# A change to a kernel

A Trainium2 kernel in raw Bass. Each change is traced through the code before it is run; then its result is given, and at the end why.

## The inputs

From the reference program:

~~~python
kernel_name = 'mk_adaln_ffn_d4_seqx_r8_746b77'
~~~

The reference program's inputs, by name, type and shape:

~~~text
x: float32 [64, 32, 512]
itok_B_8_3872: int32 [64]
itok_B_1_14: int32 [64]
itok_B_0_7: int32 [64]
itok_B_9_3973: int32 [64]
L0_cond_log_dt: float32 [32]
L0_cond_C: float32 [32, 64, 2]
L0_cond_log_A_real: float32 [32, 64]
L0_cond_A_imag: float32 [32, 64]
L0_cond_D: float32 [32]
L0_ffn_weight_fp8: float8_e4m3fn [512, 512]
L0_ffn_weight_scale: float32 [1]
L1_cond_weight: float32 [16, 512, 512]
L1_ffn_w1: float32 [1376, 512]
L1_ffn_w2: float32 [1376, 512]
L1_ffn_w3: float32 [512, 1376]
L2_cond_W: float32 [512, 512]
L2_cond_Wr: float32 [8, 512]
L2_cond_A: float32 [8, 16, 512]
L2_cond_B: float32 [8, 512, 16]
L2_ffn_Wq: float32 [64, 512]
L2_ffn_Wr: float32 [48, 64]
L2_ffn_aux_keys: float32 [128, 64]
L2_ffn_aux_values: float32 [128, 512]
L2_ffn_Wvd: float32 [32, 512]
L2_ffn_Wvu: float32 [512, 32]
L2_ffn_Wu1: float32 [128, 512]
L2_ffn_bu1: float32 [128]
L2_ffn_Wu2: float32 [1, 128]
L2_ffn_bu2: float32 [1]
L2_ffn_gate_w1: float32 []
L2_ffn_gate_bias: float32 []
L2_ffn_log_rel: float32 [128]
L3_cond_conv_w: float32 [1, 1, 5]
L3_ffn_W: float32 [512, 512]
L3_ffn_b: float32 [512]
L3_ffn_A: float32 [512, 32]
L3_ffn_Bmat: float32 [32, 512]
L3_ffn_LiMEs: float32 [8, 32]
~~~

## The kernel

This version passes the check below. Parts that the changes do not touch are left out, as marked.

~~~python
import numpy as np
import concourse.bass as bass
from concourse import mybir
from contextlib import ExitStack
f32 = mybir.dt.float32
f16 = mybir.dt.float16
bf16 = mybir.dt.bfloat16
i32 = mybir.dt.int32
u8 = mybir.dt.uint8
u16 = mybir.dt.uint16
ALU = mybir.AluOpType
ACT = mybir.ActivationFunctionType
AX = mybir.AxisListType
P = 128
NB, S, D = 64, 32, 512
TOK = NB * S
DC = D // P
TB = 4
TW = TOK // TB
NT = TW // P
TT = TOK // P
MODES = 64
LA, LC = 16, 32
PAD = P
KROW = PAD + D
GH = 2
HG = S // GH
ADAPT = 16
GB = 4
GX = 3
GA = 3
NGR = (NB + ADAPT * (GB - 1)) // GB
HID = 1376
HCH = [min(P, HID - P * c) for c in range((HID + P - 1) // P)]
NH = len(HCH)
E, R = 8, 16
BOT, RDIM, NSLOT, VB = 64, 48, 128, 32
RANK = 32
BLK = 64
HALF = 1408
SENT = 6
CMULT = LC + LA
ANCH = TOK // 2
NF4 = np.array([-1.0, -0.6961928009986877, -0.5250730514526367, -0.39491748809814453, -0.28444138169288635,
                -0.18477343022823334, -0.09105003625154495, 0.0, 0.07958029955625534, 0.16093020141124725,
                0.24611230194568634, 0.33791524171829224, 0.44070982933044434, 0.5626170039176941,
                0.7229568362236023, 1.0], np.float32)
BOUNDS = ((NF4[:-1] + NF4[1:]) * np.float32(0.5)).astype(np.float32)
STEPS = (NF4[1:] - NF4[:-1]).astype(np.float32)
STEEP = 2.0 ** 40
ROUND = float(1.5 * 2 ** 23)
LOG2E = float(np.log2(np.e))
LN2_HI = float(np.float32(0.693359375))
LN2_LO = float(np.log(2.0) - 0.693359375)
TWO_PI = 2 * np.pi
PI_A = float(np.float32(6.28125))
PI_B = float(np.float32(np.round((TWO_PI - 6.28125) * 2 ** 21) / 2 ** 21))
PI_C = float(np.float32(TWO_PI - 6.28125 - PI_B))
C_ID = 0
C_MUL = C_ID + P
C_IOTA = C_MUL + CMULT
C_L = C_IOTA + P
C_PCOL = C_L + DC
C_BND = C_PCOL + 1
C_COLS = C_BND + len(BOUNDS)
def constants():
    c = np.zeros((P, C_COLS), np.float32)
    c[:, C_ID:C_ID + P] = np.eye(P)
    c[:, C_MUL:C_MUL + CMULT] = np.concatenate([np.arange(LC), LC * np.arange(LA)])
    c[:, C_IOTA:C_IOTA + P] = np.arange(P)
    p = np.arange(P)[:, None]
    c[:, C_L:C_L + DC] = np.arange(DC) * P + p
    c[:, C_PCOL] = np.arange(P)
    c[:, C_BND:] = -BOUNDS * np.float32(STEEP)
    diag = (np.arange(NB)[:, None] == (np.arange(TOK) // S)[None, :]).astype(np.float32)
    return c, diag
def build(nc, A, out):
    ctx = ExitStack()
    with ctx:
        def sb(name, shape, dt=f32):
            return ctx.enter_context(nc.sbuf_tensor(name, shape, dt))
        ps = ctx.enter_context(nc.psum_tensor("ps", [P, 8, 512], f32))
        kpad = nc.dram_tensor("kpad", [S, KROW], f32, kind="Internal")
        xkeep = nc.dram_tensor("xkeep", [P, DC, TOK], f32, kind="Internal")
        X = sb("X", [P, DC, TOK])
        Yp = sb("Yp", [P, DC * TOK + GB * S])
        Up = sb("Up", [P, DC, TOK + (GB - 1) * S])
        yf = Yp[:, 0:DC * TOK]
        Y = yf.rearrange("p (c n) -> p c n", c=DC)
        uf = Up[:, :, :].rearrange("p c n -> p (c n)")
        uc = uf[:, 0:DC * TOK].rearrange("p (c n) -> p c n", c=DC)
        T = sb("T", [P, 2, GH, D])
# ... lines 93 to 97 left out
        def chunk(wf, c):
            return wf[:, c * DC * P:c * DC * P + DC * HCH[c]].rearrange("p (k h) -> p k h", k=DC)
        w3f = W3T[:, :, :].rearrange("p a b -> p (a b)")
        HL, HR = 64, HCH[-1] - 64
        wl0 = (NH - 1) * DC * P
        both = [wf[:, wl0 + o * 2 * HL:wl0 + (o + 1) * 2 * HL] for wf, o in ((w1f, 0), (w1f, 1), (w1f, 2), (w2f, 0))]
        rest = w2f[:, wl0 + 2 * HL:wl0 + 2 * HL + DC * 2 * HR].rearrange("p (k m h) -> p k m h", k=DC, m=2)
        cst = sb("cst", [P, C_COLS])
        ident = cst[:, C_ID:C_ID + P]
        ones = sb("ones", [P, P])
        raw = sb("raw", [P, 2, HALF])
# ... lines 109 to 113 left out
        NTR = LC + 2 * LA
        trig = w1f[:, 0:S * NTR].rearrange("p (h m) -> p h m", h=S)
        dec = w1f[:, S * NTR:S * (NTR + CMULT)].rearrange("p (h m) -> p h m", h=S)
        whole = w2f[:, 0:S * NTR].rearrange("p (h m) -> p h m", h=S)
        n0 = S * NTR
# ... lines 119 to 121 left out
        HQ = S // 4
        ksb = w2f[:, n0:n0 + HQ * LC].rearrange("p (h m) -> p h m", h=HQ)
        kdk = w2f[:, n0 + HQ * LC:n0 + 2 * HQ * LC].rearrange("p (h m) -> p h m", h=HQ)
        n0 += 2 * HQ * LC
        sm = w2f[:, n0:n0 + 32 * S].rearrange("p (k h) -> p k h", h=S)
        zpad = w3f[0:S, 5120:5120 + PAD]
        strips = [T[:, i, :, :] for i in range(2)] + [
            w3f[:, 2048 + i * GH * D:2048 + (i + 1) * GH * D].rearrange("p (k l) -> p k l", k=GH) for i in range(3)]
        NS = len(strips)
# ... lines 131 to 150 left out
        NWS, WSINC = 4, [16, 16, 32, 16]
        wd = w1f[:, (NH - 5) * DC * P:(NH - 1) * DC * P]
        wb = w2f[:, (NH - 5) * DC * P:(NH - 4) * DC * P]
        WS = [[wd[:, c * D:(c + 1) * D] for c in range(DC)], [w3f[:, DC * D + c * D:DC * D + (c + 1) * D] for c in range(DC)],
              [w3f[:, 2 * DC * D + c * D:2 * DC * D + (c + 1) * D] for c in range(DC - 1)] + [wb],
              [w3f[:, c * D:(c + 1) * D] for c in range(DC)]]
        NG = 4
# ... lines 158 to 192 left out
        UPS = ([(tb, c) for c in range(NH - 3) for tb in range(TB - 1)] +
# ... lines 194 to 196 left out
        PLAIN = [i for i, (tb, c) in enumerate(UPS) if c < NH - 1]
        U_FIRST = [1 + max(UPS.index((tb, c)) for c in range(NH)) for tb in range(TB - 1)]
        T_FIRST = TB * NH - 2
# ... lines 200 to 213 left out
        NP, KH, OH = TB // 2, (NH - 1) // 2, DC // 2
        PRODUCTS = [(kind, o) for kind in "1263754" for o in range(OH)]
        NPROD = len(PRODUCTS)
        H = slots
# ... lines 218 to 231 left out
        MIX, MIX_N = {}, 0
# ... lines 233 to 242 left out
        X_FIRST = min(UPS.index(n) for n in kept_x)
        free = [0]
        def cut(n, parts=P):
            a = free[0]
            free[0] += n
            assert free[0] <= DC * TOK
            return uf[0:parts, a:a + n]
        def tiles(n, k, parts=P):
            return cut(n * k, parts).rearrange("p (t k) -> p t k", t=n)
# ... lines 252 to 266 left out
        PR = w1f[:, 0:TT * NSLOT].rearrange("p (t k) -> p t k", t=TT)
        PT = w1f[:, 2048:4096]
        SL, ZA, YM = 0, RANK, 2 * RANK
# ... lines 270 to 284 left out
        G = yf[:, TOK:2 * TOK]
# ... lines 286 to 297 left out
        for n in """l_zq g_xs a_xs d_nrm m_ready m_used g_nrm d_xs p_w16 a_rk a_v2 p_rke a_kk g_pad d_wz p_va a_va p_lgt a_lgt l_l3 a_w16 d_w16 d_ak d_rmx g_x2 l_cst l_s4 l_s5 l_w0 l_u l_x l_len l_ids l_kpz l_kp0 l_kp1 l_kp2 l_kp3 l_dsk g_dsk d_kz l_keep l_back l_strip0 l_strip1 l_strip2 l_strip3 l_strip4 l_raw0 l_raw1 l_wa0 l_wa1 l_wa2 l_wa3 l_late l_prep l_l3w l_aim g_dec g_c p_c10 d_mix a_out1 a_up g_h
# ... lines 299 to 305 left out
            s[n] = ctx.enter_context(nc.semaphore(n))
        block = ctx.enter_context(nc.Block())
        UNITS = [(1, c) for c in range(NH)] + [(3, q) for q in range(4)]
        NU = len(UNITS)
        LEV = len(BOUNDS)
        PARTS = LEV * NU
        NCV, NF0, NAD = 10, 26, 50
        UP_A, UP_B = 21, 21
        BANKS0 = [4, 5, 0, 1, 2, 3]
        BANKS_ST = [3, 2, 5, 3]
        BANKS_AUX = [6, 7, 4, 5]
        BANKS3 = [2, 3, 6, 7, 4, 5, 0, 1]
        QB = np.cumsum([0] + [2 if k == 1 else (NH + 3) // 4 for k, _ in UNITS]).tolist()
        K_CONV = [min(max(g - 4, 0), NCV) for g in range(HG)]
        K_FFN0 = [NCV + min(2 * (n + 1), NF0) for n in range(TB * DC)]
        AD_LAST = K_FFN0[-1] + NAD
        K_AD = [K_FFN0[-1] + (a + 1) * NAD // ADAPT for a in range(ADAPT)]
        W12 = LEV * NH
        K_UP = [AD_LAST - (-(W12 - AD_LAST) * (n + 1) // UP_A) if n < UP_A else
# ... lines 325 to 327 left out
        def normed(eng, u):
            if u == 0:
                eng.wait_ge(s["g_nrm"], 1)
            else:
                eng.wait_ge(s["d_nrm"], u)
        QBANK = [6 + i % 2 if i < QB[2] else 4 + i % 4 for i in range(QB[NU])]
        def free_bank(i):
            return max([j + 1 for j in range(i) if QBANK[j] == QBANK[i]], default=0)
        def parts_of(K, i, first=0):
            return range(K[i - 1] if i else first, K[i])
        def units_between(a, b):
            return [u for u in range(NU) if a < LEV * (u + 1) <= b]
        def turns_ffn0(n):
            return units_between(K_FFN0[n - 3] if n >= 3 else 0, K_FFN0[n - 2]) if n >= 2 else []
        def turns_ad(a):
            return units_between(K_AD[a - 3] if a >= 3 else K_FFN0[-1], K_AD[a - 2]) if a >= 2 else []
        def turns_up(n):
            late = units_between(K_AD[-2], PARTS)
            at = {u: next(i for i in range(TB * NH) if K_UP[i] >= LEV * (u + 1)) + (1 if u >= NU - 2 else 2) for u in late}
            return [u for u in late if min(at[u], TB * NH - 1) == n]
        def unit_shape(u):
            return (HCH[UNITS[u][1]], 2 * D) if UNITS[u][0] == 1 else (P, HALF)
        def acc_of(u):
            return acc if u % 2 == 0 else tf if u >= 3 else acc_early
        def banks_before(u):
            return QB[u - 1] if u >= 2 else 0
# ... lines 354 to 380 left out
        def plain_to(n):
            return sum(i <= n for i in PLAIN)
        def product_done(eng, n):
            if plain_to(n):
                eng.wait_ge(s["g_h"], plain_to(n))
            if n + 1 - plain_to(n):
                eng.wait_ge(s["d_h"], n + 1 - plain_to(n))
        def done_step(p, kind, o):
            return NPROD * p + PRODUCTS.index((kind, o)) + 1
        def out_done(name, p, o):
            return 2 * OH * p + OH * ["M1", "C10"].index(name) + o + 1
        def tok(tb):
            return slice(tb * TW, (tb + 1) * TW)
        def tile(tb, t):
            return slice(tb * TW + t * P, tb * TW + (t + 1) * P)
        @block.sync
        def _(sp):
            halves = [slice(half * MODES, (half + 1) * MODES) for half in range(2)]
            sp.dma_start(sm[:, 0, :], A["log_dt"].partition_broadcast(P)).then_inc(s["l_s4"], 16)
            for r in halves:
                sp.dma_start(sm[r, 8, :], A["A_imag"]).then_inc(s["l_aim"], 16)
            sp.dma_start(cst[:, :], A["const"]).then_inc(s["l_cst"], 16)
            for i, r in enumerate(halves):
                sp.dma_start(sm[r, 3 + i, :], A["C_re"]).then_inc(s["l_s5"], 16)
                sp.dma_start(sm[r, 4 - i, :], A["C_im"]).then_inc(s["l_s5"], 16)
            sp.dma_start(leni[:, 0, :], A["len0"].partition_broadcast(P)).then_inc(s["l_len"], 16)
            sp.dma_start(leni[:, 1, :], A["len3"].partition_broadcast(P)).then_inc(s["l_len"], 16)
            sp.dma_start(w0u, A["w0"].bitcast(u8).rearrange("(c p) o -> p c o", p=P)).then_inc(s["l_w0"], 16)
            sp.dma_start(wsc[:, :], A["w0scale"].partition_broadcast(P)).then_inc(s["l_w0"], 16)
            sp.wait_ge(s["g_dsk"], 1)
            for q in range(4):
                sp.dma_start(sm[q * 32:q * 32 + 1, 5, 0:HQ], A["Dskip"][q * HQ:(q + 1) * HQ].rearrange("(a h) -> a h", a=1)
                             ).then_inc(s["l_dsk"], 16)
            for c in range(DC):
# ... lines 415 to 434 left out
            def load_x(tb):
                sp.dma_start(X[:, :, tok(tb)], A["xT"].rearrange("(c p) n -> p c n", p=P)[:, :, tok(tb)]).then_inc(s["l_x"], 16)
# ... lines 437 to 460 left out
            def keep(tb):
                sp.wait_ge(s["d_x1"], (tb + 1) * DC)
                sp.dma_start(xkeep.ap()[:, :, tok(tb)], X[:, :, tok(tb)]).then_inc(s["l_keep"], 16)
            def load_adapter(a):
                w = a % NWS
                if w == 2:
                    sp.dma_start(w3f[:, 2 * DC * D:2 * DC * D + (DC - 1) * D].rearrange("p (c o) -> p c o", c=DC - 1),
                                 A["wa"][a][0:(DC - 1) * P, :].rearrange("(c p) o -> p c o", p=P)).then_inc(s["l_wa2"], 16)
                    sp.dma_start(wb, A["wa"][a][(DC - 1) * P:, :]).then_inc(s["l_wa2"], 16)
                else:
                    dst = wd if w == 0 else w3f[:, DC * D:2 * DC * D] if w == 1 else w3f[:, 0:DC * D]
                    sp.dma_start(dst.rearrange("p (c o) -> p c o", c=DC),
                                 A["wa"][a].rearrange("(c p) o -> p c o", p=P)).then_inc(s[f"l_wa{w}"], 16)
# ... lines 474 to 525 left out
                sp.dma_start(zq[oc * RANK:(oc + 1) * RANK, :], zt[ZA:YM, :]).then_inc(s["l_zq"], 16)
            for n in range(TB * DC):
                tb, oc = n // DC, n % DC
                sp.wait_ge(s["d_o"], n + 1)
                sp.dma_start(out[oc * P:(oc + 1) * P, tok(tb)], results[n]).then_inc(s["l_out"], 16)
            sp.wait_ge(s["l_out"], 16 * TB * DC)
        @block.gpsimd
        def _(pool):
            nc.gpsimd.memset(sm[:, 5, :], 0.0).then_inc(s["g_dsk"], 1)
            nc.gpsimd.memset(kdk, 0.0).then_inc(s["g_dsk"], 1)
            pool.dma_start(idc_i[:, :], A["ids"].rearrange("(n a) -> n a", a=1)).then_inc(s["l_ids"], 16)
            pool.dma_start(idr_i[:, :], A["ids"].partition_broadcast(NB)).then_inc(s["l_ids"], 16)
            pool.wait_ge(s["l_cst"], 16)
            pool.wait_ge(s["d_ang"], 1)
            nc.gpsimd.tensor_tensor(dec, sm[:, 17, :].unsqueeze(2).to_broadcast([P, S, CMULT]),
                                    cst[:, C_MUL:C_MUL + CMULT].unsqueeze(1).to_broadcast([P, S, CMULT]),
                                    ALU.mult).then_inc(s["g_dec"], 1)
            pool.wait_ge(s["l_s5"], 64)
            pool.wait_ge(s["l_aim"], 32)
            pool.wait_ge(s["g_dec"], 1)
            nc.gpsimd.tensor_scalar(sm[MODES:P, 3, :], sm[MODES:P, 3, :], -1.0, None, ALU.mult).then_inc(s["g_c"], 1)
            pool.wait_ge(s["g_c"], 1)
            root = sm[:, 7:9, :]
            nc.gpsimd.tensor_tensor(sm[:, 20:22, :], sm[:, 3:4, :].to_broadcast([P, 2, S]), root, ALU.mult).then_inc(s["g_c"], 1)
            nc.gpsimd.tensor_tensor(sm[:, 22:24, :], sm[:, 4:5, :].to_broadcast([P, 2, S]), root, ALU.mult).then_inc(s["g_c"], 1)
            pool.wait_ge(s["g_c"], 3)
            nc.gpsimd.tensor_tensor(sm[:, 24, :], sm[:, 20, :], sm[:, 23, :], ALU.subtract).then_inc(s["g_c"], 1)
            nc.gpsimd.tensor_tensor(sm[:, 25, :], sm[:, 21, :], sm[:, 22, :], ALU.add).then_inc(s["g_c"], 1)
            for dst, src in ((l2r[:, :, :], A["wr"].rearrange("(c p) o -> p c o", p=P)), (rq48[:, :], A["wrq"]),
                             (akT[0:BOT, :], A["akT"]),
                             (akT[BOT:BOT + 1, :], A["log_rel"].partition_broadcast(1)),
                             (kk[BOT:BOT + 1, 0:NSLOT], A["log_rel"].partition_broadcast(1)),
                             (bu1[:, :], A["bu1"].rearrange("(n a) -> n a", a=1)), (wu2[:, :], A["wu2"]),
                             (gsc[:, 0:1], A["gate_w1"].partition_broadcast(P)),
                             (gsc[:, 1:2], A["gate_bias"].partition_broadcast(P)),
                             (gsc[:, 2:3], A["bu2"].partition_broadcast(P)),
                             (b3[:, :], A["b3"]), (b8[:, :], A["b3row"][0:E].partition_broadcast(P)),
                             (lim[:, :], A["lim"]), (limT[:, :], A["limT"]),
                             (cw[hi64, :], A["conv_w"].partition_broadcast(NB)),
                             (lc_i[hi64, :], A["len3"].rearrange("(n a) -> n a", a=1))):
                pool.dma_start(dst, src).then_inc(s["l_sml"], 16)
            for q in range(4):
                src = A["lang"][q]
                pool.dma_start(lan_i[q * S:(q + 1) * S, :], src.partition_broadcast(S)).then_inc(s["l_sml"], 16)
            pool.wait_ge(s["a_ang"], 4)
            nc.gpsimd.tensor_tensor(trig[:, :, 0:LC], trig[:, :, 0:LC], dec[:, :, 0:LC], ALU.mult).then_inc(s["g_dec"], 1)
            pool.wait_ge(s["l_dsk"], 64)
            pool.wait_ge(s["g_dsk"], 2)
            nc.gpsimd.tensor_copy(kdk[:, :, 0], sm[:, 5, 0:HQ]).then_inc(s["g_dsk"], 1)
            h, w = unit_shape(0)
            pool.wait_ge(s["d_rmx"], 1)
            r = raw[0:h, 0, 0:w].rearrange("p (n k) -> p n k", k=BLK)
            nc.gpsimd.tensor_tensor(r, r, rmax[0:h, 0:w // BLK].unsqueeze(2).to_broadcast([h, w // BLK, BLK]),
                                    ALU.mult).then_inc(s["g_nrm"], 1)
            pool.wait_ge(s["d_ord"], 1)
            g0 = GX + GA
            first = [pool.value_load(order[0:1, g0 + i:g0 + i + 1], min_val=0, max_val=NB - 1) for i in range(14)]
# ... lines 583 to 586 left out
            with pool.Fori((g0 + 14) // 4, NB // 4) as t:
                bs = [pool.value_load(order[0:1, bass.ds(t * 4 + i, 1)], min_val=0, max_val=NB - 1) for i in range(4)]
                for i, b in enumerate(bs):
                    pool.tensor_copy(Y[:, :, bass.ds(t * (4 * S) + i * S, S)], X[:, :, bass.ds(b * S, S)]).then_inc(s["g_xs"], 1)
            nc.gpsimd.memset(Yp[:, DC * TOK:], 0.0).then_inc(s["g_xs"], GB)
            for n in PLAIN:
                pool.wait_ge(s["a_up"], plain_to(n))
                nc.gpsimd.tensor_tensor(slots[UPS[n]], slots[UPS[n]], sg[n % 2], ALU.mult).then_inc(s["g_h"], 1)
            pool.wait_ge(s["l_back"], 16 * TB)
            for tb in range(TB - 2):
# ... lines 597 to 604 left out
            pool.wait_ge(s["p_down"], done_step(1, "5", OH - 1))
            nc.gpsimd.memset(wz[:, :, 2 * E:ZA], 0.0).then_inc(s["g_pad"], 1)
            for tb in range(TB):
                pool.wait_ge(s["a_c2"], tb + 1)
                pool.wait_ge(s["p_c2"], tb + 1)
                nc.gpsimd.tensor_tensor(X[:, :, tok(tb)], X[:, :, tok(tb)], Y[:, :, tok(tb)], ALU.add
                                        ).then_inc(s["g_xc"], 1)
            pool.wait_ge(s["d_mx"], 1)
            nc.gpsimd.partition_all_reduce(gm2, mx2, P, bass.bass_isa.ReduceOp.absmax).then_inc(s["g_mx"], 1)
        NSML = 16 * 20
        @block.scalar
        def _(act):
            for half in range(2):
                act.dma_start(sm[half * MODES:(half + 1) * MODES, 1, :], A["log_A_real"]).then_inc(s["l_s4"], 16)
            act.wait_ge(s["d_ang"], 2)
            turn1 = float(np.float32(2 * 3.1415925))
            nc.scalar.activation(sm[:, 11, :], sm[:, 10, :], ACT.Sin, scale=turn1).then_inc(s["a_ang"], 1)
            nc.scalar.activation(sm[:, 12, :], sm[:, 10, :], ACT.Sin, scale=turn1 / 2).then_inc(s["a_ang"], 1)
            act.wait_ge(s["d_ang"], 3)
            nc.scalar.activation(trig, whole, ACT.Sin, scale=-turn1).then_inc(s["a_ang"], 1)
            act.wait_ge(s["g_dec"], 1)
            nc.scalar.activation(dec, dec, ACT.Exp, scale=-1.0).then_inc(s["a_ang"], 1)
            def level(m):
                u, i = divmod(m, LEV)
                h, w = unit_shape(u)
                normed(act, u)
                if m >= 2:
                    act.wait_ge(s["m_used"], m - 1)
                nc.scalar.activation(above[0:h, m % 2, 0:w], raw[0:h, u % 2, 0:w], ACT.Relu,
                                     scale=STEEP, bias=cst[0:h, C_BND + i:C_BND + i + 1]).then_inc(s["m_ready"], 1)
            def evac_quant(u):
                for m, pairs in enumerate(quant_dests(u)):
                    act.wait_ge(s["p_qt"], QB[u] + m + 1)
                    for dst, src in pairs:
                        last = nc.scalar.activation(dst, src, ACT.Copy)
                    last.then_inc(s["a_qt"], 1)
            bounds = []
            for k in range(K_FFN0[-1]):
# ... lines 643 to 645 left out
                if k == NCV:
                    act.wait_ge(s["d_ord"], 1)
                if k >= NCV and len(bounds) <= ADAPT:
                    a = len(bounds)
                    bounds.append(act.value_load(order[0:1, NB + a:NB + a + 1], min_val=0, max_val=NGR))
            act.sem_inc(s["ad_out"], NG)
# ... lines 652 to 670 left out
            def layer1_out(p):
                for o in range(OH):
                    act.wait_ge(s["p_down"], done_step(p, "1", o))
                    if p:
                        act.wait_ge(s["d_mix"], MIX["U3", p - 1, o])
                    nc.scalar.activation(u1[o], ps[:, BANK1["1"] + o, :], ACT.Copy).then_inc(s["a_out1"], 1)
                for o in range(OH):
                    act.wait_ge(s["p_c10"], OH * p + o + 1)
                    if p:
                        act.wait_ge(s["d_mix"], MIX["T4", p])
                    nc.scalar.activation(fo[2 * p + 1][:, OH + o, :], ps[:, BANK1["c"] + o, :], ACT.Copy).then_inc(s["a_out1"], 1)
# ... lines 682 to 708 left out
            nc.scalar.activation(v1, ps[0:VB, 5, 0:NSLOT], ACT.Copy).then_inc(s["a_v1"], 1)
            nc.scalar.activation(rk, ps[0:RDIM, 4, 0:NSLOT], ACT.Copy, scale=float(RDIM ** -0.5)).then_inc(s["a_rk"], 1)
            nc.scalar.activation(wrn, ps[0:RDIM, 4, NSLOT:NSLOT + BOT], ACT.Copy).then_inc(s["a_rk"], 1)
            act.wait_ge(s["p_w16"], 1)
# ... lines 713 to 721 left out
            def logits(tb):
                act.wait_ge(s["p_lgt"], tb + 1)
                if tb:
                    act.wait_ge(s["p_lg"], tb)
                nc.scalar.activation(lgT, ps[:, 1, 0:P], ACT.Copy).then_inc(s["a_lgt"], 1)
            def rank_in(tb):
                act.wait_ge(s["p_ha"], tb + 1)
                if tb:
                    act.wait_ge(s["d_hg"], tb)
                nc.scalar.activation(ha, ps[:, 0, :], ACT.Copy).then_inc(s["a_ha"], 1)
                act.wait_ge(s["d_gl"], tb + 1)
                nc.scalar.activation(ge, ge, ACT.Exp).then_inc(s["a_ge"], 1)
            logits(0)
            rank_in(0)
            act.wait_ge(s["p_va"], 1)
            nc.scalar.activation(va, ps[:, 3, 0:P], ACT.Copy).then_inc(s["a_va"], 1)
            for tb in range(TB):
# ... lines 739 to 759 left out
                for t in range(NT):
                    k = tb * NT + t
                    nc.scalar.activation(PR[:, k, :], am[:, t, :], ACT.Exp, bias=nmx[:, t:t + 1],
                                         accum_out=den[:, k:k + 1]).then_inc(s["a_pr"], 1)
            act.wait_ge(s["d_un"], 1)
            nc.scalar.activation(gq[:, 2, :], gq[:, 1, :], ACT.Sigmoid, scale=gsc[:, 0:1], bias=gsc[:, 1:2]
                                 ).then_inc(s["a_gt"], 1)
            def turned(tb):
                act.wait_ge(s["p_pt"], tb + 1)
                nc.scalar.activation(PT[:, tok(tb)], ps[:, 4 + tb % 2, :], ACT.Copy).then_inc(s["a_pt"], 1)
            def slices(tb):
                act.wait_ge(s["p_za"], tb + 1)
                nc.scalar.activation(zt[:, tok(tb)], ps[0:YM, tb, :], ACT.Copy).then_inc(s["a_zt"], 1)
# ... lines 773 to 783 left out
            act.wait_ge(s["d_lg3"], 1)
            nc.scalar.activation(pr3, lg3, ACT.Exp).then_inc(s["a_e3"], 1)
            act.wait_ge(s["d_th"], 1)
            nc.scalar.activation(mk3, mk3, ACT.Sigmoid, scale=2.0).then_inc(s["a_mk"], 1)
            for k in range(2):
                act.wait_ge(s["p_wt"], k + 1)
                nc.scalar.activation(wT[:, k * 512:(k + 1) * 512], ps[0:E, k, :], ACT.Copy).then_inc(s["a_wt"], 1)
        @block.tensor
        def _(pe):
            def mm(o, l, r, start, stop, **kw):
                return nc.tensor.matmul(o, l, r, start=start, stop=stop, **kw)
            pe.wait_ge(s["d_pp"], 1)
            pe.wait_ge(s["g_dec"], 2)
            pe.wait_ge(s["d_kz"], 1)
            for i in range(HQ):
                for q in range(4):
                    h = q * HQ + i
                    last = mm(ps[q * 32:q * 32 + LA, 6, i * LC:(i + 1) * LC], pc[:, h, :], trig[:, h, 0:LC], True, True)
            last.then_inc(s["p_k"], 1)
            pe.wait_ge(s["l_cst"], 16)
            pe.wait_ge(s["d_ones"], 1)
            pe.wait_ge(s["d_oneh"], 1)
            mm(ps[0:1, 5, 0:NB], cst[0:NB, C_PCOL:C_PCOL + 1], oneh[:, 0:NB], True, True)
            mm(ps[0:1, 5, NB:NB + ADAPT + 1], ones[0:NB, 0:1], oneh[:, NB:], True, True).then_inc(s["p_ord"], 1)
            def turn_unit(u):
# ... lines 809 to 851 left out
            for n in range(TB * DC):
                tb, oc = n // DC, n % DC
                if n >= len(BANKS0):
                    pe.wait_ge(s["d_x1"], n - len(BANKS0) + 1)
                for c in range(DC):
                    last = mm(ps[:, BANKS0[n % len(BANKS0)], :], w0[:, c, oc * P:(oc + 1) * P], Y[:, c, tok(tb)], c == 0, c == DC - 1)
                last.then_inc(s["p_ffn0"], 1)
                for u in turns_ffn0(n):
                    if u == 0:
                        turn_unit(u)
                if n < TB * DC - 1:
                    bounds += [pe.value_load(order[0:1, NB + a:NB + a + 1], min_val=0, max_val=NGR)
                               for a in range(len(bounds), min(len(bounds) + 2, ADAPT + 1))]
            turn_unit(1)
            pe.wait_ge(s["ad_out"], NG)
# ... lines 867 to 969 left out
            def prepare_values():
                pe.wait_ge(s["a_v1"], 1)
                mm(ps[:, 7, :], v1, wvu, True, True)
                for c in range(DC):
                    last = mm(ps[:, 5, c * NSLOT:(c + 1) * NSLOT], wvu[:, c * P:(c + 1) * P], v1, True, True)
                last.then_inc(s["p_v2"], 1)
                pe.wait_ge(s["a_rk"], 2)
                mm(ps[0:BOT, 4, 256:256 + NSLOT], wrn, rk, True, True).then_inc(s["p_rke"], 1)
# ... lines 978 to 990 left out
            def logits(tb):
                if tb >= 2:
                    pe.wait_ge(s["a_q"], tb - 1)
                for c in range(DC):
                    for t in range(NT):
                        last = mm(ps[32 * t:32 * t + E, 1, 0:P], l2r[:, c, :], X[:, c, tile(tb, t)], c == 0, c == DC - 1)
                last.then_inc(s["p_lgt"], 1)
            def rank_in(tb):
                for c in range(DC):
                    last = mm(ps[:, 0, :], l2a[:, c, :], X[:, c, tok(tb)], c == 0, c == DC - 1)
                last.then_inc(s["p_ha"], 1)
            def turn_logits(tb):
                pe.wait_ge(s["a_lgt"], tb + 1)
                nc.tensor.transpose(ps[:, 2, 0:P], lgT, ident).then_inc(s["p_lg"], 1)
            def slices(tb, part=range(DC)):
                if tb == 1:
                    pe.wait_ge(s["a_q"], TB)
                if tb == 2:
                    pe.wait_ge(s["d_st"], TT)
                pe.wait_ge(s["g_xc"], tb + 1)
                for c in part:
                    mm(ps[:, tb, :], wz[:, c, :], X[:, c, tok(tb)], c == 0, False)
# ... lines 1013 to 1090 left out
            def slices_aux(tb):
                pe.wait_ge(s["a_pt"], tb + 1)
                mm(ps[:, tb, :], va, PT[:, tok(tb)], False, True).then_inc(s["p_za"], 1)
            def turn_probs(tb):
                pe.wait_ge(s["d_pn"], tb + 1)
                if tb >= 2:
                    pe.wait_ge(s["a_pt"], tb - 1)
                for t in range(NT):
                    last = nc.tensor.transpose(ps[:, 4 + tb % 2, t * P:(t + 1) * P], PR[:, tb * NT + t, :], ident)
                last.then_inc(s["p_pt"], 1)
# ... lines 1101 to 1111 left out
            def aux(n):
                tb, oc = n // DC, n % DC
                if n >= 4:
                    pe.wait_ge(s["d_x3"], n - 3)
                mm(ps[:, BANKS_AUX[n % 4], :], v2[:, oc * P:(oc + 1) * P], PT[:, tok(tb)], True, True).then_inc(s["p_aux"], 1)
# ... lines 1117 to 1133 left out
            def spread_gates(tb):
                pe.wait_ge(s["d_gex"], tb + 2)
                if tb:
                    pe.wait_ge(s["a_g"], tb)
                else:
                    pe.wait_ge(s["a_zt"], 2)
                    pe.wait_ge(s["d_yd"], 2)
                for k, half in ((0, slice(YM, P)), (1, slice(0, YM))):
                    mm(ps[:, k, :], ones[half, :], gex[tb + k], True, True).then_inc(s["p_gb"], 1)
            def ranks(tb):
                if tb == 0:
                    pe.wait_ge(s["a_wt"], 2)
                mm(ps[:, tb // 2, tb % 2 * 256:tb % 2 * 256 + 256], lim4[:, :], wT[:, tb * 256:(tb + 1) * 256], True, True
                   ).then_inc(s["p_pm"], 1)
            def lift(n):
                tb, oc = n // DC, n % DC
                pe.wait_ge(s["d_zp"], tb + 1)
                g = slice(oc * RANK, (oc + 1) * RANK)
                mm(ps[:, BANKS3[n % 8], :], bm4[g, :], zq[g, tok(tb)], False, True).then_inc(s["p_o"], 1)
# ... lines 1153 to 1184 left out
        def _(dve):
            V = nc.vector
            count = [0]
            def link(ins):
                count[0] += 1
                ins.then_inc(s["v_step"], 1)
                dve.wait_ge(s["v_step"], count[0])
            def tt(o, a, b, op):
                link(V.tensor_tensor(o, a, b, op))
            def ts(o, a, x, y, op0, op1):
                link(V.tensor_scalar(o, a, x, y, op0, op1))
            def stt(o, a, x, b, op0, op1):
                link(V.scalar_tensor_tensor(out=o, in0=a, scalar=x, in1=b, op0=op0, op1=op1))
            V.memset(ones[:, :], 1.0).then_inc(s["d_ones"], 1)
            V.memset(zpad, 0.0).then_inc(s["d_zp0"], 1)
            V.memset(ps[:, 6, 0:HQ * LC], 0.0).then_inc(s["d_kz"], 1)
            dve.wait_ge(s["l_s4"], 48)
            def expm1(x, y, one, w, sign=1):
                k, r, p, sc_ = w
                ts(k, x, sign * LOG2E, ROUND, ALU.mult, ALU.add)
                ts(k, k, ROUND, -126.0, ALU.subtract, ALU.max)
                stt(r, k, -LN2_HI, x, ALU.mult, ALU.add if sign > 0 else ALU.subtract)
                stt(r, k, -LN2_LO, r, ALU.mult, ALU.add)
                ts(p, r, 1.0 / 40320, None, ALU.mult, ALU.bypass)
# ... lines 1209 to 1215 left out
            def pair(i):
                return sm[:, i:i + 2, :]
            def twice(i):
                return sm[:, i:i + 1, :].to_broadcast([P, 2, S])
            expm1(pair(0), pair(6), False, [pair(9 + 2 * i) for i in range(4)])
            root = pair(7)
            dve.wait_ge(s["l_aim"], 32)
            V.tensor_tensor(pair(17), root, twice(6), ALU.mult).then_inc(s["d_ang"], 1)
            dve.wait_ge(s["d_ang"], 1)
            a_, b_, n_, f_ = (sm[:, i, :] for i in (17, 18, 9, 10))
            ts(n_, b_, float(1 / TWO_PI), ROUND, ALU.mult, ALU.add)
            ts(n_, n_, ROUND, None, ALU.subtract, ALU.bypass)
            for c in (PI_A, PI_B, PI_C):
                stt(b_, n_, -c, b_, ALU.mult, ALU.add)
            V.tensor_scalar(f_, b_, float(1 / TWO_PI), None, ALU.mult).then_inc(s["d_ang"], 1)
            dve.wait_ge(s["d_ang"], 2)
            dve.wait_ge(s["l_cst"], 16)
            mul = cst[:, C_MUL:C_MUL + CMULT].unsqueeze(1).to_broadcast([P, S, CMULT])
            tt(trig[:, :, 0:CMULT], f_.unsqueeze(2).to_broadcast([P, S, CMULT]), mul, ALU.mult)
            ts(trig[:, :, CMULT:], trig[:, :, LC:CMULT], 0.25, None, ALU.add, ALU.bypass)
            ts(trig[0:MODES, :, 0:LC], trig[0:MODES, :, 0:LC], 0.25, None, ALU.add, ALU.bypass)
            ts(whole, trig, ROUND, None, ALU.add, ALU.bypass)
            V.scalar_tensor_tensor(out=whole, in0=whole, scalar=ROUND, in1=trig, op0=ALU.subtract, op1=ALU.subtract
                                   ).then_inc(s["d_ang"], 1)
            em1, sb_, hb = (sm[:, i, :] for i in (19, 11, 12))
            expm1(a_, em1, True, [sm[:, i, :] for i in (13, 14, 15, 16)], -1)
            stt(pair(0), root, 0.5, root, ALU.mult, ALU.mult)
            tt(sm[:, 2, :], sm[:, 0, :], sm[:, 1, :], ALU.add)
            link(V.reciprocal(sm[:, 2, :], sm[:, 2, :]))
            dve.wait_ge(s["a_ang"], 2)
            drop, zr, zi = (sm[:, i, :] for i in (13, 26, 27))
            stt(drop, hb, -2.0, hb, ALU.mult, ALU.mult)
            stt(zr, drop, 1.0, em1, ALU.add, ALU.mult)
            tt(zr, zr, drop, ALU.add)
            stt(zi, em1, 1.0, sb_, ALU.add, ALU.mult)
            dve.wait_ge(s["g_c"], 5)
            tt(pair(28), twice(24), pair(26), ALU.mult)
            tt(pair(30), twice(25), pair(26), ALU.mult)
            tt(sm[:, 14, :], sm[:, 31, :], sm[:, 28, :], ALU.subtract)
            tt(sm[:, 15, :], sm[:, 29, :], sm[:, 30, :], ALU.add)
            tt(pair(30), pair(14), twice(2), ALU.mult)
            al, be = sm[:, 30, :], sm[:, 31, :]
            dve.wait_ge(s["a_ang"], 3)
            tt(pc, trig[:, :, CMULT:], al.unsqueeze(2).to_broadcast([P, S, LA]), ALU.mult)
            tt(pq, trig[:, :, LC:CMULT], be.unsqueeze(2).to_broadcast([P, S, LA]), ALU.mult)
            tt(pc, pc, pq, ALU.add)
            dve.wait_ge(s["a_ang"], 4)
            V.tensor_tensor(pc, pc, dec[:, :, LC:], ALU.mult).then_inc(s["d_pp"], 1)
            dve.wait_ge(s["p_k"], 1)
            dve.wait_ge(s["g_dsk"], 3)
            V.tensor_tensor(ksb, ps[:, 6, 0:HQ * LC].rearrange("p (h c) -> p h c", c=LC), kdk, ALU.add).then_inc(s["d_k"], 1)
            dve.wait_ge(s["l_ids"], 32)
            link(V.tensor_copy(idc[:, :], idc_i[:, :]))
            link(V.tensor_copy(keyr[:, :], idr_i[:, :]))
            ts(idc[:, :], idc[:, :], 0.0, float(ADAPT - 1), ALU.max, ALU.min)
            ts(keyr[:, :], keyr[:, :], 0.0, float(ADAPT - 1), ALU.max, ALU.min)
            stt(keyc[:, :], idc[:, :], float(NB), cst[0:NB, C_PCOL:C_PCOL + 1], ALU.mult, ALU.add)
            stt(keyr[:, :], keyr[:, :], float(NB), cst[0:NB, C_IOTA:C_IOTA + NB], ALU.mult, ALU.add)
            link(V.tensor_scalar(below[:, :], keyr[:, :], keyc[:, 0:1], None, ALU.is_lt))
            link(V.reduce_sum(rank[:, :], below[:, :], AX.X))
            link(V.tensor_scalar(oneh[:, 0:NB], cst[0:NB, C_IOTA:C_IOTA + NB], rank[:, 0:1], None, ALU.is_equal))
            V.tensor_scalar(oneh[:, NB:], cst[0:NB, C_IOTA:C_IOTA + ADAPT + 1], idc[:, 0:1], None, ALU.is_gt
                            ).then_inc(s["d_oneh"], 1)
            def start_unit(u):
# ... lines 1280 to 1291 left out
                if u == 0:
                    return
                V.tensor_tensor(r, r, rmax[0:h, 0:nb].unsqueeze(2).to_broadcast([h, nb, BLK]), ALU.mult
                                ).then_inc(s["d_nrm"], 1)
                normed(dve, u)
            def level(m):
                u, i = divmod(m, LEV)
                h, w = unit_shape(u)
                ac = acc_of(u)[0:h, 0:w]
                if m == LEV:
                    for q in range(4):
                        dve.wait_ge(s[f"l_kp{q}"], 16)
                if i == 0 and banks_before(u):
                    dve.wait_ge(s["p_qt"], banks_before(u))
                if i == 5 and u + 1 < NU:
                    start_unit(u + 1)
                dve.wait_ge(s["m_ready"], m + 1)
                src = above[0:h, m % 2, 0:w]
                if i == 0:
                    V.tensor_scalar(ac, src, float(STEPS[0]), float(NF4[0]), ALU.min, ALU.add
                                    ).then_inc(s["m_used"], 1)
                else:
                    V.scalar_tensor_tensor(out=ac, in0=src, scalar=float(STEPS[i]), in1=ac,
                                           op0=ALU.min, op1=ALU.add).then_inc(s["m_used"], 1)
                dve.wait_ge(s["m_used"], m + 1)
                if i == LEV - 1:
                    nb = w // BLK
                    acb = ac.rearrange("p (n k) -> p n k", k=BLK)
                    V.tensor_tensor(acb, acb, amax[0:h, u % 2, 0:nb].unsqueeze(2).to_broadcast([h, nb, BLK]), ALU.mult
                                    ).then_inc(s["d_dq"], 1)
                    dve.wait_ge(s["d_dq"], u + 1)
            def conv_out(g):
                dve.wait_ge(s["p_conv"], g + 1)
                V.tensor_tensor(Y.rearrange("p c (b s) -> p c s b", s=S)[:, :, g * GH:(g + 1) * GH, :],
                                ps[:, g % 6, :].rearrange("p (c k b) -> p c k b", c=DC, k=GH),
                                mnat[:, :, :].unsqueeze(2).to_broadcast([P, DC, GH, NB]), ALU.mult
                                ).then_inc(s["d_conv"], 1)
            start_unit(0)
# ... lines 1330 to 1338 left out
            link(V.tensor_copy(gord[:, 0:ADAPT + 1], ps[0:1, 5, NB:NB + ADAPT + 1]))
            tt(n_, gord[:, 1:ADAPT + 1], gord[:, 0:ADAPT], ALU.subtract)
            ts(m_, n_, 1.0 / GB, 0.5 - 0.5 / GB, ALU.mult, ALU.add)
            ts(m_, m_, ROUND, None, ALU.add, ALU.bypass)
            ts(m_, m_, ROUND, None, ALU.subtract, ALU.bypass)
            link(V.memset(gord[:, 0:1], 0.0))
            link(V.tensor_copy(gord[:, 1:ADAPT + 1], m_))
# ... lines 1346 to 1385 left out
            def hidden(n):
                h = HCH[UPS[n][1]]
                dve.wait_ge(s["a_silu"], n + 1)
                tb, c = UPS[n]
                if tb % 2 == 0:
                    for j in range(2):
                        o = slice(j * HR, (j + 1) * HR)
                        V.tensor_tensor(slots[tb + j, c][HL:h, :], sg[n % 2][o, :], ps[o, 2 + n % 2, :], ALU.mult)
                V.tensor_tensor(slots[tb, c][0:HL, :], sg[n % 2][HL:2 * HL, :], ps[HL:2 * HL, n % 2, :], ALU.mult
                                ).then_inc(s["d_h"], 1)
# ... lines 1396 to 1409 left out
            def load_places(tb):
                n = TW // S
                places[tb] = [dve.value_load(order[0:1, tb * n + i:tb * n + i + 1], min_val=0, max_val=NB - 1) for i in range(n)]
            def add_back(tb, ocs, src):
                for i, b in enumerate(places[tb]):
                    dve.tensor_tensor(X[:, ocs, bass.ds(b * S, S)], X[:, ocs, bass.ds(b * S, S)],
                                      src[:, :, i * S:(i + 1) * S], ALU.add).then_inc(s["d_x2"], 1)
            def mix(o, a, b, op):
                V.tensor_tensor(o, a, b, op).then_inc(s["d_mix"], 1)
            def sums1(p):
                lo, hi = 2 * p, 2 * p + 1
                if p:
                    dve.wait_ge(s["p_down"], done_step(p - 1, "5", OH - 1))
                for k in range(KH):
                    mix(T1[k], H[hi, k], H[lo, k], ALU.subtract)
                dve.wait_ge(s["d_mix"], MIX["T1", p])
                for k in range(KH):
                    mix(T2[k], H[hi, KH + k], T1[k], ALU.subtract)
            def sums3(p):
                for k in range(KH):
                    mix(H[2 * p + 1, k], H[2 * p + 1, KH + k], H[2 * p + 1, k], ALU.subtract)
            def sums4(p):
                dve.wait_ge(s["p_down"], done_step(p, "2", OH - 1))
                dve.wait_ge(s["d_mix"], MIX["T2", p])
                for k in range(KH):
                    mix(H[2 * p, KH + k], H[2 * p, KH + k], T2[k], ALU.subtract)
            def read(kind, o):
                return ps[:, BANK1[kind] + o, :]
            def first_sums(p):
                for o in range(OH):
                    dve.wait_ge(s["a_out1"], out_done("M1", p, o))
                    dve.wait_ge(s["p_down"], done_step(p, "2", o))
                    mix(fo[2 * p][:, o, :], u1[o], read("2", o), ALU.add)
            def middle_sums(p):
                for o in range(OH):
                    dve.wait_ge(s["p_down"], done_step(p, "6", o))
                    dve.wait_ge(s["d_mix"], MIX["C11", p, o])
                    mix(u1[o], u1[o], read("6", o), ALU.add)
                load_places(TB - 2 + p)
                for o in range(OH):
                    dve.wait_ge(s["p_down"], done_step(p, "7", o))
                    dve.wait_ge(s["d_mix"], MIX["U1", p, o])
                    mix(fo[2 * p][:, OH + o, :], u1[o], read("7", o), ALU.add)
            def last_sums(p, o):
                c12, c22 = fo[2 * p + 1][:, o, :], fo[2 * p + 1][:, OH + o, :]
                dve.wait_ge(s["p_down"], done_step(p, "5", o))
                dve.wait_ge(s["a_out1"], out_done("C10", p, o))
                dve.wait_ge(s["d_mix"], MIX["U2", p, o])
                mix(c12, u1[o], read("5", o), ALU.add)
                mix(c22, c22, fo[2 * p][:, OH + o, :], ALU.add)
                dve.wait_ge(s["d_mix"], MIX["V2", p, o])
                mix(c22, c22, read("5", o), ALU.add)
                mix(c12, c12, read("3", o), ALU.add)
# ... lines 1463 to 1578 left out
            def add_aux(tb):
                for oc in range(DC):
                    n = tb * DC + oc
                    dve.wait_ge(s["p_aux"], n + 1)
                    V.tensor_tensor(X[:, oc, tok(tb)], X[:, oc, tok(tb)], ps[:, BANKS_AUX[n % 4], :], ALU.add
                                    ).then_inc(s["d_x3"], 1)
# ... lines 1585 to 1599 left out
            for tb in range(TB):
                V.tensor_tensor(gex[tb].rearrange("p (b s) -> p b s", s=S),
                                diag[:, tok(tb)].rearrange("p (b s) -> p b s", s=S),
                                ysm[:, 2:3, 0:S].to_broadcast([NB, TW // S, S]), ALU.mult).then_inc(s["d_gex"], 1)
            add_aux(2)
            add_aux(3)
# ... lines 1606 to 1628 left out
            for t in range(8):
                link(V.max(tp3[:, t, :], pr3[:, t, :]))
            V.tensor_tensor(mk3, pr3, tp3[:, :, 1:2].to_broadcast([P, 8, E]), ALU.subtract).then_inc(s["d_th"], 1)
            dve.wait_ge(s["a_mk"], 1)
            tt(tm3, pr3, mk3, ALU.mult)
            link(V.tensor_reduce(ss3[:, 3, :], tm3, AX.X, ALU.add))
            ts(ss3[:, 3, :], ss3[:, 3, :], 1e-9, None, ALU.add, ALU.bypass)
            link(V.reciprocal(ss3[:, 4, :], ss3[:, 3, :]))
            V.tensor_tensor(tm3, tm3, ss3[:, 4, :].unsqueeze(2).to_broadcast([P, 8, E]), ALU.mult).then_inc(s["d_w3"], 1)
            dve.wait_ge(s["l_zq"], 16 * DC)
            for tb in range(TB):
# ... lines 1640 to 1649 left out
def kernel(**inputs):
# ... lines 1651 to 1681 left out
    arrays, A = {}, {}
    for name, a in lay.items():
        a = _np.ascontiguousarray(a)
        arrays[f"in_{name}"] = a
        A[name] = nc.dram_tensor(f"in_{name}", a.shape, _mybir.dt.from_np(a.dtype), kind="ExternalInput").ap()
    out = nc.dram_tensor("out_T", (D, TOK), f32, kind="ExternalOutput").ap()
# ... lines 1688 to 1691 left out
~~~

## The check

Each version is built for the chip and then run in the instruction-level simulator with its race detector on. The run must end, and the outputs must be finite and agree with the reference within bounds. A version can fail by a data race, a semaphore race, a deadlock, NaN or inf, wrong values, a read of memory that it has not written, or a refusal by the build. The simulator fills memory that was never written with NaN and refuses most reads of bytes that still belong to an earlier tile.

## Change 1, to the kernel above

~~~diff
--- before.py
+++ after.py
@@ -62,7 +62,8 @@
 C_L = C_IOTA + P
 C_PCOL = C_L + DC
 C_BND = C_PCOL + 1
-C_COLS = C_BND + len(BOUNDS)
+C_NEG = C_BND + len(BOUNDS)
+C_COLS = C_NEG + CMULT
 def constants():
     c = np.zeros((P, C_COLS), np.float32)
     c[:, C_ID:C_ID + P] = np.eye(P)
@@ -71,7 +72,8 @@
     p = np.arange(P)[:, None]
     c[:, C_L:C_L + DC] = np.arange(DC) * P + p
     c[:, C_PCOL] = np.arange(P)
-    c[:, C_BND:] = -BOUNDS * np.float32(STEEP)
+    c[:, C_BND:C_NEG] = -BOUNDS * np.float32(STEEP)
+    c[:, C_NEG:] = -c[:, C_MUL:C_MUL + CMULT]
     diag = (np.arange(NB)[:, None] == (np.arange(TOK) // S)[None, :]).astype(np.float32)
     return c, diag
 def build(nc, A, out):
@@ -396,6 +398,7 @@
         @block.sync
         def _(sp):
             halves = [slice(half * MODES, (half + 1) * MODES) for half in range(2)]
+            sp.dma_start(sm[halves[0], 1, :], A["log_A_real"]).then_inc(s["l_s4"], 16)
             sp.dma_start(sm[:, 0, :], A["log_dt"].partition_broadcast(P)).then_inc(s["l_s4"], 16)
             for r in halves:
                 sp.dma_start(sm[r, 8, :], A["A_imag"]).then_inc(s["l_aim"], 16)
@@ -535,22 +538,6 @@
             nc.gpsimd.memset(kdk, 0.0).then_inc(s["g_dsk"], 1)
             pool.dma_start(idc_i[:, :], A["ids"].rearrange("(n a) -> n a", a=1)).then_inc(s["l_ids"], 16)
             pool.dma_start(idr_i[:, :], A["ids"].partition_broadcast(NB)).then_inc(s["l_ids"], 16)
-            pool.wait_ge(s["l_cst"], 16)
-            pool.wait_ge(s["d_ang"], 1)
-            nc.gpsimd.tensor_tensor(dec, sm[:, 17, :].unsqueeze(2).to_broadcast([P, S, CMULT]),
-                                    cst[:, C_MUL:C_MUL + CMULT].unsqueeze(1).to_broadcast([P, S, CMULT]),
-                                    ALU.mult).then_inc(s["g_dec"], 1)
-            pool.wait_ge(s["l_s5"], 64)
-            pool.wait_ge(s["l_aim"], 32)
-            pool.wait_ge(s["g_dec"], 1)
-            nc.gpsimd.tensor_scalar(sm[MODES:P, 3, :], sm[MODES:P, 3, :], -1.0, None, ALU.mult).then_inc(s["g_c"], 1)
-            pool.wait_ge(s["g_c"], 1)
-            root = sm[:, 7:9, :]
-            nc.gpsimd.tensor_tensor(sm[:, 20:22, :], sm[:, 3:4, :].to_broadcast([P, 2, S]), root, ALU.mult).then_inc(s["g_c"], 1)
-            nc.gpsimd.tensor_tensor(sm[:, 22:24, :], sm[:, 4:5, :].to_broadcast([P, 2, S]), root, ALU.mult).then_inc(s["g_c"], 1)
-            pool.wait_ge(s["g_c"], 3)
-            nc.gpsimd.tensor_tensor(sm[:, 24, :], sm[:, 20, :], sm[:, 23, :], ALU.subtract).then_inc(s["g_c"], 1)
-            nc.gpsimd.tensor_tensor(sm[:, 25, :], sm[:, 21, :], sm[:, 22, :], ALU.add).then_inc(s["g_c"], 1)
             for dst, src in ((l2r[:, :, :], A["wr"].rearrange("(c p) o -> p c o", p=P)), (rq48[:, :], A["wrq"]),
                              (akT[0:BOT, :], A["akT"]),
                              (akT[BOT:BOT + 1, :], A["log_rel"].partition_broadcast(1)),
@@ -567,7 +554,20 @@
             for q in range(4):
                 src = A["lang"][q]
                 pool.dma_start(lan_i[q * S:(q + 1) * S, :], src.partition_broadcast(S)).then_inc(s["l_sml"], 16)
-            pool.wait_ge(s["a_ang"], 4)
+            pool.wait_ge(s["l_s5"], 64)
+            pool.wait_ge(s["l_aim"], 32)
+            pool.wait_ge(s["d_ang"], 1)
+            pool.wait_ge(s["g_dsk"], 2)
+            nc.gpsimd.tensor_scalar(sm[MODES:P, 3, :], sm[MODES:P, 3, :], -1.0, None, ALU.mult).then_inc(s["g_c"], 1)
+            pool.wait_ge(s["g_c"], 1)
+            root = sm[:, 7:9, :]
+            nc.gpsimd.tensor_tensor(sm[:, 20:22, :], sm[:, 3:4, :].to_broadcast([P, 2, S]), root, ALU.mult).then_inc(s["g_c"], 1)
+            nc.gpsimd.tensor_tensor(sm[:, 22:24, :], sm[:, 4:5, :].to_broadcast([P, 2, S]), root, ALU.mult).then_inc(s["g_c"], 1)
+            pool.wait_ge(s["g_c"], 3)
+            nc.gpsimd.tensor_tensor(sm[:, 24, :], sm[:, 20, :], sm[:, 23, :], ALU.subtract).then_inc(s["g_c"], 1)
+            nc.gpsimd.tensor_tensor(sm[:, 25, :], sm[:, 21, :], sm[:, 22, :], ALU.add).then_inc(s["g_c"], 1)
+            pool.wait_ge(s["g_dec"], S)
+            pool.wait_ge(s["a_ang"], 3)
             nc.gpsimd.tensor_tensor(trig[:, :, 0:LC], trig[:, :, 0:LC], dec[:, :, 0:LC], ALU.mult).then_inc(s["g_dec"], 1)
             pool.wait_ge(s["l_dsk"], 64)
             pool.wait_ge(s["g_dsk"], 2)
@@ -614,16 +614,17 @@
         NSML = 16 * 20
         @block.scalar
         def _(act):
-            for half in range(2):
-                act.dma_start(sm[half * MODES:(half + 1) * MODES, 1, :], A["log_A_real"]).then_inc(s["l_s4"], 16)
+            act.dma_start(sm[MODES:P, 1, :], A["log_A_real"]).then_inc(s["l_s4"], 16)
+            act.wait_ge(s["l_cst"], 16)
+            act.wait_ge(s["d_ang"], 1)
+            for h in range(S):
+                nc.scalar.activation(dec[:, h, :], cst[:, C_NEG:C_NEG + CMULT], ACT.Exp, scale=sm[:, 17, h:h + 1]).then_inc(s["g_dec"], 1)
             act.wait_ge(s["d_ang"], 2)
             turn1 = float(np.float32(2 * 3.1415925))
             nc.scalar.activation(sm[:, 11, :], sm[:, 10, :], ACT.Sin, scale=turn1).then_inc(s["a_ang"], 1)
             nc.scalar.activation(sm[:, 12, :], sm[:, 10, :], ACT.Sin, scale=turn1 / 2).then_inc(s["a_ang"], 1)
             act.wait_ge(s["d_ang"], 3)
             nc.scalar.activation(trig, whole, ACT.Sin, scale=-turn1).then_inc(s["a_ang"], 1)
-            act.wait_ge(s["g_dec"], 1)
-            nc.scalar.activation(dec, dec, ACT.Exp, scale=-1.0).then_inc(s["a_ang"], 1)
             def level(m):
                 u, i = divmod(m, LEV)
                 h, w = unit_shape(u)
@@ -793,7 +794,7 @@
             def mm(o, l, r, start, stop, **kw):
                 return nc.tensor.matmul(o, l, r, start=start, stop=stop, **kw)
             pe.wait_ge(s["d_pp"], 1)
-            pe.wait_ge(s["g_dec"], 2)
+            pe.wait_ge(s["g_dec"], S + 1)
             pe.wait_ge(s["d_kz"], 1)
             for i in range(HQ):
                 for q in range(4):
@@ -1259,7 +1260,7 @@
             tt(pc, trig[:, :, CMULT:], al.unsqueeze(2).to_broadcast([P, S, LA]), ALU.mult)
             tt(pq, trig[:, :, LC:CMULT], be.unsqueeze(2).to_broadcast([P, S, LA]), ALU.mult)
             tt(pc, pc, pq, ALU.add)
-            dve.wait_ge(s["a_ang"], 4)
+            dve.wait_ge(s["g_dec"], S)
             V.tensor_tensor(pc, pc, dec[:, :, LC:], ALU.mult).then_inc(s["d_pp"], 1)
             dve.wait_ge(s["p_k"], 1)
             dve.wait_ge(s["g_dsk"], 3)
~~~

### Trace

1. The diff, hunk by hunk.
 - Constants: `C_NEG = C_BND + 15`, and `C_COLS` grows by `CMULT` = 48 fp32 columns. `constants()` bounds the `C_BND` slice and fills `C_NEG:` with the negated multipliers.
 - SP: one new DMA of `log_A_real` into `sm[0:64, 1, :]`, on `l_s4`.
 - Pool, early part: the `dec` product and the `g_c` chain are removed, with waits on `l_cst`, `d_ang`, `l_s5`, `l_aim`, `g_dec` and `g_c`.
 - Pool, late part: the `g_c` chain returns after the small DMAs. It is followed by waits `g_dec >= S` and `a_ang >= 3` before the `trig` product.
 - ACT: it issues only the upper half of `log_A_real`. It waits for `l_cst` and `d_ang >= 1`, then runs 32 Exp activations into `dec[:, h, :]`, each adding 1 to `g_dec`. The old Exp and its `a_ang` increment go.
 - PE: `g_dec` 2 becomes `S + 1` = 33.
 - DVE: `a_ang` 4 becomes `g_dec` 32.

2. Constants. `BOUNDS` has 15 entries, so `c[:, C_BND:C_NEG]` is 15 wide and takes the 15 values. Without the new bound the assignment would no longer fit, and the bound is there. `C_NEG:C_COLS` is 48 wide and receives `-c[:, C_MUL:C_MUL + 48]`, which was filled earlier in the function. `cst` is declared `[P, C_COLS]` and is loaded whole from `A["const"]`, so the new columns arrive under `l_cst`. The first multiplier becomes -0.0, whose exponential is still 1. Growth is 192 bytes per partition. Some declarations are left out, so a full space total cannot be formed.

3. `l_s4`. Before: one SP DMA and two ACT DMAs, 3 × 16 = 48. After: SP issues two (row 1 lower half, row 0) and ACT one (row 1 partitions 64..127), again 48. `dve.wait_ge(s["l_s4"], 48)` needs every one of them, so a partial sum cannot pass it. The two halves of row 1 are disjoint and together cover 128 partitions.

4. Is the ACT scale operand legal and written? `sm[:, 17, h:h+1]` is `[128, 1]` fp32 in SBUF. The Trainium skill's ScalarE page allows a `[128,1]` per-partition pointer for scale, computing `func(scale*in + bias)`. Row 17 comes from `V.tensor_tensor(pair(17), root, twice(6), ALU.mult).then_inc(s["d_ang"], 1)`, and ACT waits for `d_ang >= 1`. Trips h = 0, 16, 31 read columns 0, 16, 31 of row 17 and write `dec[:, h, :]`, 48 elements each, matching the 48 input columns.

5. Does the value match? Old: `exp(-(row17 * mul))`. New: `exp(row17 * (-mul))`. Negation is exact and the bias stays at its default as in the removed call, so the results agree. All S slices of 48 are covered, the same bytes the full `dec` call covered.

6. Can row 17 be overwritten while the 32 activations run? After `d_ang` 1, DVE writes rows 9, 10 and 18 (`n_`, `f_`, `b_`). It then writes `trig` and `whole`, and calls `expm1(a_, em1, ...)` with result row 19 and work rows 13..16. `a_` is the input; part of `expm1` is left out, but its printed lines write only `k`, `r`, `p`. Pool writes rows 3 (upper half) and 20..25. ACT writes rows 11 and 12 later on its own queue. Row 17 is untouched on the printed lines. Later reuse of `sm` bytes after `d_pp` has the DVE wait on all 32 activations behind it.

7. Do the `dec` writes collide with `trig`? `trig` occupies w1f elements 0..2559 (32 × 80) and `dec` 2560..4095 (32 × 48). DVE may fill `trig` while ACT fills `dec`; the ranges are disjoint, and `whole` is in w2f.

8. `g_dec` counts. ACT contributes 1..32. Pool contributes one more, only after `pool.wait_ge(s["g_dec"], S)`. So value 32 can come only from all 32 Exp instructions, and DVE's wait for 32 before `dec[:, :, LC:]` covers every slice. Could PE's 33 be met without Pool's product? ACT stops at 32, so the 33rd is always Pool's. Two engines share the counter, but the order is forced.

9. `a_ang`. The remaining increments are Sin row 11, Sin row 12, Sin `trig`: total 3. Printed waits are 2 and 3 on DVE and 3 on Pool; no printed wait for 4 survives. Lines left out of other engines could hold one, which the text cannot show. Pool's `a_ang >= 3` covers `trig` written by Sin, and `g_dec >= S` covers `dec`. Both inputs of the product are therefore complete.

10. Pool writes `trig[:, :, 0:LC]` in place while DVE reads `trig[:, :, CMULT:]` and `trig[:, :, LC:CMULT]`. Columns 0..15 against 16..79: no shared element. DVE's earlier full read of `trig` into `whole` carries `d_ang` 3, which ACT awaits before the Sin, so it precedes Pool.

11. The moved `g_c` chain. Row 3 and row 4 need `l_s5` 64 (four DMAs), row 8 needs `l_aim` 32, row 7 needs `d_ang` 1; all are waited. The negation adds 1, waited before rows 20..23 are made; then `g_c >= 3` before rows 24 and 25. DVE's `g_c >= 5` still matches five increments. The GPSIMD page warns that successive Pool instructions are no barrier between cores; here every operation keeps the same partitions in and out, and the waits stand anyway. Rows 20..25 have no other printed user until DVE reads 24 and 25 after 5.

12. Removed Pool waits. `l_cst` guarded `cst`, which no printed Pool instruction reads now. `g_dec >= 1` before the row 3 negation guarded nothing on row 3. The small DMAs are now issued before `d_ang`. Their printed destinations (`l2r`, `akT`, `kk`, `gsc` and others) have no printed early user, though some declarations are left out.

13. Cycle check. ACT Exp needs `l_cst` and `d_ang` 1; that DVE product needs `l_s4` and `l_aim`. ACT Sin needs `d_ang` 2 and 3, reached by DVE without Pool or ACT results. Pool's `g_c` chain needs DMAs, `d_ang` 1 and its own two memsets (`g_dsk` 2). SP's wait `g_dsk >= 1` comes from the first memset, after the `l_s5`, `l_aim` and `l_cst` DMAs are issued. DVE waits for `a_ang` 2, `g_c` 5, `a_ang` 3, `g_dec` 32: all reachable. PE then receives 33.

14. Weighing. No printed line yields a fault. The riskiest new access is ACT's per-column read of row 17 with its write into `dec`, closed by `act.wait_ge(s["d_ang"], 1)` ahead and `dve.wait_ge(s["g_dec"], S)` behind. The residue is an unseen wait on `a_ang` 4, an unseen alias, or the 192 bytes of space. The forecast is that the version passes.

Verdict before the run: it passes the check (chance of passing: 88 in 100).

### Result

The version passed the check. It also gave the right result on a Trainium2 chip.

## Why change 1 passed

A near version failed with a data race:

~~~text
RaceCondition: Serialization hazard (Pool instruction with Q7 core 4 writing SBUF partitions 64-79 then Pool instruction with Q7 core 0 writing SBUF partitions 64-79): the earlier instruction is Pool instruction #6 and engine Pool is only synchronized with Pool instructions through #4 when the current instruction issues; two Q7 cores both reading, or both writing, the same 16 SBUF partitions at the same time can corrupt data and hang the Pool engine (seen on trn2 hardware). Make the Pool engine wait for the earlier instruction's completion before it issues the current one.
Earlier instruction:
[cut]
~~~

From that version to this one:

~~~diff
--- before.py
+++ after.py
@@ -558,4 +558,5 @@
             pool.wait_ge(s["l_aim"], 32)
             pool.wait_ge(s["d_ang"], 1)
+            pool.wait_ge(s["g_dsk"], 2)
             nc.gpsimd.tensor_scalar(sm[MODES:P, 3, :], sm[MODES:P, 3, :], -1.0, None, ALU.mult).then_inc(s["g_c"], 1)
             pool.wait_ge(s["g_c"], 1)
~~~

The weakest place is the first instruction of the moved `g_c` chain. Both memsets, on `sm[:, 5, :]` and `kdk`, start at partition 0, so core 4 writes partitions 64-79. The negation on `sm[MODES:P, 3, :]` starts at partition 64, so core 0 serves those same partitions. The bytes differ, so no data dependence shows the danger. The rule comes from the message: two Q7 cores both reading, or both writing, the same 16 partitions at once can corrupt data and hang Pool. The GPSIMD page adds that consecutive Pool instructions are no barrier between cores.

The near version has no wait on either memset before the negation; its other waits there concern DMAs and `d_ang`. Its message has core 4 writing 64-79, then core 0 writing 64-79, with the earlier one #6 and Pool synchronized only through #4. It does not name the source lines; #6 is likely the `kdk` memset. `pool.wait_ge(s["g_dsk"], 2)` needs the increments of both memsets, since the third `g_dsk` increment comes later on Pool.

In the kernel before the change, the `dec` product, also starting at partition 0, followed the memsets, and `pool.wait_ge(s["g_dec"], 1)` stood before the negation. Each core finishes its share of the memsets before its share of that product, so the wait covered them too. Change 1 removes both.

The trace in hindsight. No step tests the pair that decides the case. Step 1 leaves out the added `g_dsk` wait; step 13 mentions `g_dsk` 2 only as reachable. Step 11 looks at partitions inside the chain and not at the memsets before it. Its reason, "every operation keeps the same partitions in and out, and the waits stand anyway", is also wrong as a dismissal: the negation starts at partition 64 and the products after it at partition 0, so different cores serve partitions 64-79, and `pool.wait_ge(s["g_c"], 1)` is needed between them. Step 12 considers the removed `g_dec` wait for row 3 alone, though it also kept the cores apart.

Step 7 is false: "elements 0..2559 (32 × 80) and `dec` 2560..4095". With `LA, LC = 16, 32`, `NTR` is 64, so `trig` is 0..2047 and `dec` 2048..3583; still disjoint. Step 10 is false: "Columns 0..15 against 16..79"; the columns are 0..31 against 32..63.

Steps 2, 6, 9 and 12 left doubts over left-out lines. The pass settles the doubts about an unseen `a_ang` wait, an alias and space for this check.

To carry over. When a Pool wait or instruction is removed or moved, compare the start partitions of the Pool instructions on either side: where two starts give the same 16 partitions to different cores, both reading or both writing them, a completion wait or an explicit drain must stand between them even if the bytes are disjoint.
